# A change to a kernel

A Trainium2 kernel in raw Bass. Each change is traced through the code before it is run; then its result is given, and at the end why.

## The inputs

The reference program's inputs, by name, type and shape:

~~~text
L0_attn_x: float32 [4, 1024, 256]
L0_attn_Wq: float32 [256, 256]
L0_attn_Wk: float32 [256, 256]
L0_attn_Wv: float32 [256, 256]
L0_ffn_theta: float32 [256, 256]
L0_ffn_phi: float32 [256, 256]
L0_ffn_theta_noise: float32 [256, 256]
L0_ffn_phi_noise: float32 [256, 256]
L1_attn_w_qkv: float32 [3, 16, 16, 256]
L1_attn_w_o: float32 [256, 256]
L1_ffn_w1_w: float32 [1024, 256]
L1_ffn_w1_s: float32 [1024]
L1_ffn_w2_w: float32 [1024, 256]
L1_ffn_w2_s: float32 [1024]
L1_ffn_h1_w: float32 [1024, 1024]
L1_ffn_h1_s: float32 [1024]
L1_ffn_h2_w: float32 [1024, 1024]
L1_ffn_h2_s: float32 [1024]
L1_ffn_w3_w: float32 [256, 1024]
L1_ffn_w3_s: float32 [256]
~~~

## The kernel

This version passes the check below. Parts that the changes do not touch are left out, as marked.

~~~python
from contextlib import ExitStack
import concourse.bass as bass
import numpy as np
from concourse import mybir
B, S, D = 4, 1024, 256
HID = 1024
H, DK = 16, 16
P = 128
BANK = 512
KC = D // P
HC = HID // P
ST = S // P
HALF = 4
# ... lines 14 to 33 left out
SC1 = 1.0 / DK ** 0.5
G = 4
NST = 4
# ... lines 37 to 42 stand in the diff
PIECE = 512
TRIG_STEPS = 9
GRP = 4
NXA = 3
# ... lines 47 to 51 left out
def rows(w):
    return w.rearrange("(c p) n -> p c n", p=P)
def half_of(ap, b, half):
    return ap[b].rearrange("(t p) d -> p t d", p=P)[:, HALF * half:HALF * (half + 1), :]
# ... lines 56 to 58 left out
    def wait_ge(self, sem, value):
        if value > self.met.get(sem.name, 0):
            self.met[sem.name] = value
            self.e.wait_ge(sem, value)
class Ring:
    def __init__(self, banks):
        self.banks, self.turn, self.holder, self.bank, self.before = list(banks), 0, {}, {}, {}
    def take(self, unit):
        b = self.banks[self.turn % len(self.banks)]
        self.turn += 1
        self.bank[unit], self.before[unit], self.holder[b] = b, self.holder.get(b), unit
# ... lines 70 to 78 left out
    out, outs = [], []
# ... lines 80 to 90 left out
        side = [[] for _ in range(ST)]
# ... lines 92 to 134 left out
    out, outs, late = [], [], []
# ... lines 136 to 168 left out
def order_third():
# ... lines 170 to 175 left out
    first = {"tr3": "trlo3", "qk3": "qklo3"}
# ... lines 177 to 183 left out
    h0, h1 = proj(0, 0), proj(0, 1)
# ... lines 185 to 187 left out
    out += [("begin3",)]
    plan = {}
# ... lines 190 to 196 stand in the diff
            at([max(s0 - (36 if g % G else 25), -LEAD)], [("stack3", g, None)])
        at([s0 - 6, s0 - 5], [("best3", g), ("putmax3", g)])
        at([s0 + 7, s0 + NS + 3], [("unturn3", g, 0), ("unturn3", g, 1)])
    for b in range(B):
        s0, end = b * G * NS, (b + 1) * G * NS
        post = []
# ... lines 203 to 216 stand in the diff
                i, k0, width = MAXBLOCKS[ahead[1]]
                products += [("score3", *ahead, pair, side) for side in range(2)]
# ... lines 219 to 221 left out
        if 0 <= s < total and STEPS[s % NS][1] * P >= STEPS[s % NS][0] * BANK:
            units.append(("mask3", s))
        if 0 <= s - 2 < total:
# ... lines 225 to 255 stand in the diff
                out += side.pop(0)
        if more:
            out += [u for oc in range(GRP) for u in (("silu4", n + 1, oc), ("gate4", n + 1, oc))]
    out += [("last4", 2 * B - 1, t) for t in range(HALF)]
    return out + [("ostats4", 2 * B - 1), ("oapply4", 2 * B - 1), ("add4", 2 * B - 1), ("done4",)]
def sandwich(nc, x_in, wq0, wk0, wv0, theta, phi, theta_n, phi_n, wqkvT, woT, w1T, w2T, h1T, h2T,
# ... lines 262 to 268 stand in the diff
                group = GROUPS.get(unit[0], unit[0])
                count[group] = count.get(group, 0) + 1
                at[(name, "end") if unit == ("end",) else unit] = count[group]
                of_kind.setdefault(unit[0], []).append(unit)
# ... lines 273 to 280 stand in the diff
                ring1.take(unit)
        for unit in orders["second"]:
            if unit[0] in hands_back:
                ring2.take(unit)
        for unit in orders["third"]:
            if unit[0] == "begin3":
# ... lines 287 to 304 stand in the diff
            before = splits[n - 3] if n >= 3 else None
            return raw3[:, n % 3, :], done("pool", split_of[before[0]], *before[1:]) if before else (sem("start"), 0)
# ... lines 307 to 309 left out
        def sem(name):
            if name not in signals:
                signals[name] = ctx.enter_context(nc.semaphore(name.replace(" ", "_")))
            return signals[name]
        def done(engine, *unit):
            return sem(f"{engine} {GROUPS.get(unit[0], unit[0])}"), at[unit]
        def nth(engine, kind, n):
            if n >= 0 and kind in GROUPS:
                return done(engine, *of_kind[kind][n])
            return sem(f"{engine} {GROUPS.get(kind, kind)}"), max(n + 1, 0)
        def mark(engine, kind):
            return sem(f"{engine} {GROUPS.get(kind, kind)}"), 1
        def back(ring, unit):
            before = ring.before[unit]
            if before is None:
                return sem("start"), 0
            engine = hands_back[before[0]]
            if before[0] in ("tr3", "qk3") and before[1] == 0:
                engine = {"tr3": "dve trlo3", "qk3": "dve qklo3"}[before[0]]
            if engine == "all":
                engine = "dve trlo4" if fast_form["now"] else "act tr4"
            if before[0] == "dense4":
                return sem("act dense4"), GRP * (at[before[:-1]] - 1) + before[-1] + 1
            engine, _, kind = engine.partition(" ")
            return done(engine, *((kind,) + before[1:] if kind else before))
# ... lines 335 to 337 left out
            def up(self):
                self.n += 1
                return self.sem, 1
            def last(self):
                return self.sem, self.n
        def sb(where, name, shape, dt=f32):
            return where.enter_context(nc.sbuf_tensor(name, shape, dt))
        psum = ctx.enter_context(nc.psum_tensor("psum", [P, 8, BANK], f32))
# ... lines 346 to 354 left out
        shared = shared_xn[:, 0, :, :]
        xs = nc.dram_tensor("x_stream", (B, S, D), f32).ap()
# ... lines 357 to 360 left out
        weights = {"w1": w1T, "w2": w2T, "h1": h1T, "h2": h2T, "w3": w3T}
# ... lines 362 to 364 left out
            xT1 = [[sb(ph, f"xT0_{i}{k}", [P, KC, S], f32r) for k in ("hi", "lo")] for i in range(2)]
            qT = [[sb(ph, f"qT{i}_{k}", [P, KC, S], f32r) for k in ("hi", "lo")] for i in range(2)]
            wm = [sb(ph, f"wm_{k}", [P, KC, D], f32r) for k in ("hi", "lo")]
            v1 = [[sb(ph, f"v{i}_{k}", [P, ST, D], f32r) for k in ("hi", "lo")] for i in range(2)]
            raw1 = sb(ph, "raw", [P, 4, PIECE])
            prob = sb(ph, "prob", [P, 2, S])
            pT = [sb(ph, f"pT_{k}", [P, ST, P], f32r) for k in ("hi", "lo")]
            mx, nb, den, rden = [sb(ph, name, [P, 2]) for name in ("mx0", "nb0", "den0", "rden0")]
            w0 = [[sb(ph, f"w0{n}_{k}", [P, KC, D], f32r) for k in ("hi", "lo")] for n in range(3)]
# ... lines 374 to 377 left out
        with ExitStack() as ph:
            xn2 = sb(ph, "xn2", [P, 2, HALF, D])
            y2 = sb(ph, "y2", [P, 2, HALF, D])
            xT2 = [[sb(ph, f"xT1_{i}{k}", [P, KC, BANK], f32r) for k in ("hi", "lo")] for i in range(2)]
            sq = sb(ph, "sq", [P, 2, 2 * D])
            pw = sb(ph, "pw", [P, 2, HALF, D])
# ... lines 384 to 426 stand in the diff
        def flag_branch(e, w, tallies, emit):
            value = e.value_load(flag[0:1, 0:1], min_val=0, max_val=1)
# ... lines 429 to 438 left out
        def perform(order, does):
            for unit in orders[order]:
                if unit[0] in does:
                    does[unit[0]](*unit[1:])
        def barrier(e, w, name, *own):
            for wait in own:
                w.wait_ge(*wait)
            e.drain().then_inc(sem("layers"), 1)
            w.wait_ge(sem("layers"), 5 * at[(name, "end")])
        def tensor(e):
            w = Waits(e)
            def mm3(o, terms, start=True, stop=True):
                ops = [p for (lh, ll), (rh, rl) in terms for p in ((lh, rh), (lh, rl), (ll, rh))]
                for n, (l, r) in enumerate(ops):
                    m = e.matmul(o, l, r, start=start and n == 0, stop=stop and n == len(ops) - 1)
                return m
            def turn(bank, n, src):
                return e.transpose(psum[:, bank, n * P:(n + 1) * P], src, ident[:, :])
            w.wait_ge(sem("pool const"), 8)
            def tr1(b, h, c):
# ... lines 459 to 462 left out
                src = spare1 if (b, h) == (0, 1) else shared
# ... lines 464 to 545 left out
            perform("second", {"tr2": tr2, "tile2": tile2, "verdict": verdict, "end": lambda: barrier(e, w, "second")})
# ... lines 547 to 632 left out
            def wo3(b, h, t):
                u = ("wo3", b, h, t)
                w.wait_ge(*back(ring3, u))
                w.wait_ge(*done("pool", "otrsplit3", b, h, t))
                for n in range(2):
                    tok = slice(n * P, (n + 1) * P)
# ... lines 639 to 646 stand in the diff
                    engine, _, kind = split.partition(" ")
                    return done(engine, kind, *unit)
# ... lines 649 to 659 stand in the diff
                    w.wait_ge(sem(f"load {name}"), 16)
                    w.wait_ge(*back(ring4, u))
                    bank, cols, last = ring4.bank[u], slice(oc * P, (oc + 1) * P), (KC - 1, len(f.parts) - 1)
# ... lines 663 to 669 stand in the diff
                    kind = ("gate4", "dense4", "dense4")[layer]
                    if kind == "gate4":
                        nr = n * HC + c
                    else:
                        nr = (2 * n + layer - 1) * HC + c
# ... lines 675 to 695 stand in the diff
                    w.wait_ge(sem("load w3"), 16)
                    w.wait_ge(*back(ring4, u))
                    for c in range(HC):
                        w.wait_ge(*hidden(i, n, 2, c))
                        for k, h in enumerate(f.hid[i]):
# ... lines 701 to 707 stand in the diff
            w, own = Waits(e), Tally("act own")
            w.wait_ge(sem("pool const"), 8)
# ... lines 710 to 807 left out
            perform("second", {"tr2": tr2, "tile2": tile2, "root2": root2, "stats2": std("in", "stats2"),
                               "ostats2": std("out", "ostats2"), "stats2t": stats2t, "oapply2": oapply2,
                               "end": lambda: barrier(e, w, "second")})
# ... lines 811 to 858 left out
            def st3(s, pair, side):
# ... lines 860 to 863 left out
                e.activation(pr[:, 2 * (s % 3) + pair, side, 0:width], psum[:, ring3.bank["st3", s, pair, side], 0:width], ACT.Exp,
                             scale=SC1).then_inc(*mark("act", "st3"))
            def otr3(b, h, t):
                dst, free = raw_of(("otr3", b, h, t))
                w.wait_ge(*done("pe", "otr3", b, h, t))
                w.wait_ge(*free)
                e.activation(dst, psum[:, ring3.bank["otr3", b, h, t], :], ACT.Copy).then_inc(*mark("act", "otr3"))
            def wo3(b, h, t):
# ... lines 872 to 881 stand in the diff
                        return nth("pe", "last4", HALF * (n - 1) - 1) if n > 1 else (sem("start"), 0)
                    if layer == 1:
                        return nth("pe", "last4", HALF * n - 1) if n else (sem("start"), 0)
# ... lines 885 to 894 stand in the diff
                                 scale=f.sc["s1"][:, oc:oc + 1]).then_inc(*mark("act", "silu4"))
                def gate4(n, oc):
                    if f.fast:
# ... lines 898 to 901 left out
                        e.activation(f.hid[n % 2][0][:, oc, :], f.raw[:, k, :], ACT.Copy).then_inc(*mark("act", "gate4"))
                def dense4(n, layer, half):
                    i = (n + layer) % 2
                    for q in range(GRP):
# ... lines 906 to 911 stand in the diff
                            w.wait_ge(*raw_free(turns_["raw"]))
                            turns_["raw"] += 1
                            e.activation(f.raw[:, k, :], psum[:, bank, :], ACT.Gelu,
                                         scale=f.sc[("h1", "h2")[layer]][:, oc:oc + 1]).then_inc(*mark("act", "dense4"))
                            w.wait_ge(*nth("act", "dense4", nr))
                            w.wait_ge(*hidden_free(1 - i, n, layer + 1))
                            e.activation(f.hid[1 - i][0][:, oc, :], f.raw[:, k, :], ACT.Copy).then_inc(*mark("act", "dense4 hi"))
                        else:
# ... lines 920 to 926 stand in the diff
            if unit[0] == "gate4":
                raw_turns.append(("gate4 lo", unit[1] * HC + unit[2]))
# ... lines 929 to 932 left out
        def stack_rows(g, half):
            gl = g % G
            cols = slice(0, S) if half is None else slice(half * BANK, (half + 1) * BANK)
# ... lines 936 to 943 left out
        def vector(e):
            w, own = Waits(e), Tally("dve own")
            def moments_of(way, src, tiles=range(HALF)):
                stat, mv = moments[way][:2]
                first = own.n
                for t in tiles:
                    e.bn_stats(stat[:, t, :], src(t)).then_inc(*own.up())
                for t in tiles:
                    first += 1
                    w.wait_ge(own.sem, first)
                    m = e.bn_aggr(mv[:, t, :], stat[:, t, :])
                    if t < HALF - 1:
                        m.then_inc(*own.up())
                return m
# ... lines 958 to 972 left out
            def normalise(way, src, dst, tiles=range(HALF)):
                _, mv, _, rstd, _ = moments[way]
                for t in tiles:
                    m = e.tensor_scalar(dst(t), src(t), mv[:, t, 0:1], rstd[:, t:t + 1], ALU.subtract, ALU.mult)
                return m
            def low(kind, dst, src, hi):
                return e.tensor_tensor(dst, src, plain(hi), ALU.subtract).then_inc(*mark("dve", kind))
# ... lines 980 to 1186 left out
                e.scalar_tensor_tensor(mT[1][:, :], psum[0:4 * ST, ring3.bank["putmax3", g], 0:P], -1.0, plain(mT[0][:, :]), ALU.mult,
                                       ALU.subtract).then_inc(*mark("dve", "sendmax3"))
# ... lines 1189 to 1217 left out
            def oapply3(b, h, part):
# ... lines 1219 to 1221 left out
            def stats3t():
                w.wait_ge(sem("load shared3"), 16 * (2 * B - 1))
                w.wait_ge(*done("dve", "apply3", B - 1, 1, 1))
                moments_of("in", lambda t: shared[:, t, :]).then_inc(*own.up())
                guess("in", "stats3t")
# ... lines 1227 to 1253 stand in the diff
                        turns_["raw"] += 1
# ... lines 1255 to 1261 stand in the diff
                    if f.fast:
                        w.wait_ge(*done("act", "gate4", n, oc))
                        low("gate4 lo", f.hid[n % 2][1][:, oc, :], dst, f.hid[n % 2][0][:, oc, :])
                def dense4(n, layer, half):
                    if not f.fast:
                        return
                    for q in range(GRP):
                        oc = half * GRP + q
                        k, H = turns_["raw"] % 2, f.hid[(n + layer + 1) % 2]
                        turns_["raw"] += 1
                        w.wait_ge(*nth("act", "dense4 hi", (2 * n + layer) * HC + oc))
                        low("dense4 lo", H[1][:, oc, :], f.raw[:, k, :], H[0][:, oc, :])
                def last4(n, t):
# ... lines 1275 to 1277 left out
                    e.tensor_tensor(f.y[:, t, :], psum[:, ring4.bank["last4", n, t], 0:D], f.s3b[:, :],
                                    ALU.mult).then_inc(*mark("dve", "last4"))
                def ostats4(n):
                    w.wait_ge(*done("dve", "last4", n, HALF - 1))
                    w.wait_ge(*(done("dve", "oapply4", n - 1) if n else nth("dve", "oapply3", 4 * B - 1)))
                    moments_of("out", lambda t: f.y[:, t, :]).then_inc(*own.up())
                    guess("out", "ostats4")
# ... lines 1285 to 1291 stand in the diff
            if (b, h) == (0, 1):
                return sem("load xr"), 16
            return sem("load shared3"), 16 * (2 * b + h - 1)
        def gpsimd(e):
# ... lines 1296 to 1319 left out
            def add(kind, dst, y, *ready):
                for r in ready:
                    w.wait_ge(*r)
                e.tensor_tensor(dst, dst, y, ALU.add).then_inc(*mark("pool", kind))
# ... lines 1324 to 1359 left out
            def mask3(s):
# ... lines 1361 to 1364 left out
            def sendmax3(g):
                w.wait_ge(*done("act", "putmax3", g))
                w.wait_ge(*done("dve", "sendmax3", g))
                for side in range(2):
                    for k in range(2):
                        d = 64 * side + KR + k
                        e.dma_start(Qs[g % NST][d:d + 1, :, :].rearrange("o a (t q) -> o (a t) q", q=P).bitcast(f32),
# ... lines 1372 to 1390 stand in the diff
            w = Waits(e)
            def xload(n):
                e.dma_start(x[:, n * HALF:(n + 1) * HALF, :], half_of(x_in, *divmod(n, 2))).then_inc(sem(f"half {n}"), 16)
# ... lines 1394 to 1424 left out
                               "end": lambda: barrier(e, w, "second", *[(sem(f"half {n}"), 32) for n in range(2 * B)])})
# ... lines 1426 to 1443 left out
            def oload3(b, h):
# ... lines 1445 to 1449 left out
            def add3(b, h):
                w.wait_ge(*done("pool", "add3", b, h))
                e.dma_start(half_of(xs, b, h), xr[:, :, :]).then_inc(sem(f"half {2 * b + h}"), 16)
            def load3t():
# ... lines 1454 to 1483 stand in the diff
        block.scalar(scalar)
        block.vector(vector)
        block.gpsimd(gpsimd)
        block.sync(sync)
def kernel(**inputs):
# ... lines 1489 to 1491 left out
    wo = a["L1_attn_w_o"].T.reshape(2, 4, 2, DK, D).transpose(1, 0, 2, 3, 4).reshape(D, D)
# ... lines 1493 to 1504 left out
    for name, v in laid.items():
        v = np.ascontiguousarray(v)
        arrays[f"in_{name}"] = v
        args.append(nc.dram_tensor(f"in_{name}", v.shape, mybir.dt.from_np(v.dtype), kind="ExternalInput").ap())
    args.append(nc.dram_tensor("out_x", (B, S, D), f32, kind="ExternalOutput").ap())
# ... lines 1510 to 1512 left out
~~~

## The check

Each version is built for the chip and then run in the instruction-level simulator with its race detector on. The run must end, and the outputs must be finite and agree with the reference within bounds. A version can fail by a data race, a semaphore race, a deadlock, NaN or inf, wrong values, a read of memory that it has not written, or a refusal by the build. The simulator fills memory that was never written with NaN and refuses most reads of bytes that still belong to an earlier tile. The race detector takes semaphore waits and drains, with what follows from them, as order. Queue order serves between TensorE's matmuls and transposes, except in the row-tile case below; on another engine it does not order a compute instruction's write after an earlier compute instruction's read, whatever the distance. It also counts as data races, when nothing orders them, two engines on one PSUM bank and 32-partition quadrant, reads included; two matmuls from different row tiles of one tiling mode into one bank and quadrant; and two Pool instructions in which different Q7 cores both read or both write the same 16 partitions, the cores being counted from each operand's start partition. A wait on an engine's compute instruction covers its earlier compute instructions. Most reads of SBUF or PSUM bytes last written under another tensor's name are refused, padding included.

## Change 1, to the kernel above

~~~diff
--- before.py
+++ after.py
@@ -37,6 +37,8 @@
 STEPS = [(c, j) for c in range(S // BANK) for j in range(4 * (c + 1))]
 NS = len(STEPS)
 LEAD = NS + 5
+STEPS3 = B * G * NS
+SPLIT = STEPS3 - LEAD
 KR = 3 * DK
 VW = DK + 1
 VB = 2 * DK
@@ -190,7 +192,7 @@
     def at(steps, units):
         for step, unit in zip(steps, units, strict=True):
             plan.setdefault(step, []).append(unit)
-    total = B * G * NS
+    total = STEPS3
     for g in range(B * G):
         s0 = g * NS
         if g:
@@ -203,14 +205,20 @@
         for half in range(2):
             post += [("oload3", b, half), ("otr3", b, half, 0), ("wo3", b, half, 0), ("otr3", b, half, 2), ("wo3", b, half, 2),
                      ("begin ostats3", b, half), ("ostats3", b, half), ("oapply3", b, half, 0), ("oapply3", b, half, 1)]
-        at([end + n for n in (-4, -4, -2, -1, 0, 1, 2, 5, 6, 7, 4, 5, 6, 8, 9, 10, 13, 14)], post)
+        second = (7, 4, 5, 6, 8, 9, 10, 13, 14) if b + 1 < B else (7, 4, 6, 5, 7, 8, 9, 12, 13)
+        at([end + n for n in (-4, -4, -2, -1, 0, 1, 2, 5, 6, *second)], post)
         if b + 1 < B:
             at([s0 + n for n in (-14, -12, -11, -8, -7, -1, 0)], pre(b + 1, 0))
             at([s0 + n for n in (10, 11, 12, 13, 14, 15)], proj(b + 1, 0))
             at([s0 + n for n in (1, 9, 10, 11, 12, 16, 17)], pre(b + 1, 1))
             at([s0 + n for n in (18, 19, 20, 21, 22, 23)], proj(b + 1, 1))
-    at([total - 8, total - 5, total - 3], [("load3t",), ("stats3t",), ("apply3t",)])
+    at([total - 60, total - 56, total - 54], [("load3t",), ("stats3t",), ("apply3t",)])
+    at([total - 32], [("wload3",)])
+    rest = []
     for s in range(-LEAD, total + 18):
+        if s >= SPLIT:
+            rest.append([])
+        step = rest[-1] if rest else out
         products, units, ahead = [], [], divmod(s + LEAD, NS) if s + LEAD < total else None
         for pair in range(2):
             if ahead:
@@ -225,31 +233,53 @@
             units.append(("pv3", s - 2))
         finish, late = late, []
         for u in products + finish + units + plan.get(s, []):
-            out.append(u)
+            step.append(u)
             if u[0] in follow:
                 late.append((follow[u[0]], *u[1:]))
             if u[0] == "oapply3" and u[3]:
-                out.append(("add3", *u[1:3]))
+                step.append(("add3", *u[1:3]))
             if u[0] == "pv3":
                 c, j = STEPS[u[1] % NS]
                 if j == 4 * c + 3:
-                    out.append(("keep3", u[1] // NS, c))
-    return out + [("end",)]
-def order_fourth():
-    out = [("wload4",), ("tr4", 0, 0), ("trlo4", 0, 0), ("tr4", 0, 1), ("trlo4", 0, 1)]
-    out += [u for oc in range(GRP) for u in (("silu4", 0, oc), ("gate4", 0, oc))]
-    outs = []
-    for n in range(2 * B):
+                    step.append(("keep3", u[1] // NS, c))
+    return out, rest
+def order_fourth(rest):
+    out = [("wload4",), ("scales4",)]
+    gates = [u for oc in range(HC) for u in (("esilu4", 0, oc), ("gate4", 0, oc))]
+    steps, rest = rest[:LEAD], rest[LEAD:]
+    for k, units in enumerate(steps):
+        out += units
+        if k == 0:
+            out += [("tr4", 0, 0), ("trlo4", 0, 0), ("tr4", 0, 1), ("trlo4", 0, 1)]
+        else:
+            out.append(gates.pop(0))
+    out += gates
+    def ahead(n):
+        return [[("stats4", n)], [("apply4", n)],
+                [("tr4", n, 0), ("trlo4", n, 0), ("tr4", n, 1), ("trlo4", n, 1)], []]
+    side = ahead(1)
+    for layer in range(2):
+        for half in range(2):
+            for c in range(HC):
+                if rest:
+                    units = rest.pop(0)
+                    out += units + [("h2load",)] * (("pv3", STEPS3 - 1) in units)
+                    if not rest:
+                        out += [("w3load",), ("xload4", 0), ("end3",)]
+                out.append(("part4", 0, layer, half, c))
+            out.append(("dense4", 0, layer, half))
+            out += side.pop(0)
+    out += [u for oc in range(GRP) for u in (("silu4", 1, oc), ("gate4", 1, oc))]
+    for n in range(1, 2 * B):
         more = n + 1 < 2 * B
         if more:
             out.append(("xload4", n + 1))
-        if n:
-            out += [("last4", n - 1, t) for t in range(HALF)]
-            outs = [("ostats4", n - 1), ("oapply4", n - 1), ("add4", n - 1)]
+        out += [("last4", n - 1, t) for t in range(HALF)]
+        outs = [("ostats4", n - 1), ("oapply4", n - 1), ("add4", n - 1)]
         for oc in range(GRP, HC):
             out += [("silu4", n, oc), ("gate4", n, oc)]
-        side = [("stats4", n + 1), ("apply4", n + 1), ("tr4", n + 1, 0), ("trlo4", n + 1, 0), ("tr4", n + 1, 1), ("trlo4", n + 1, 1)] if more else []
-        side = [side[:1], side[1:2] + outs[:1], side[2:] + outs[1:], []]
+        side = ahead(n + 1) if more else [[], [], [], []]
+        side = [side[0], side[1] + outs[:1], side[2] + outs[1:], []]
         for layer in range(2):
             for half in range(2):
                 out.append(("dense4", n, layer, half))
@@ -262,7 +292,8 @@
              w3T, s1, s2, sh1, sh2, s3, out):
     ctx = ExitStack()
     with ctx:
-        orders = {"first": order_first(), "second": order_second(), "third": order_third(), "fourth": order_fourth()}
+        third, rest = order_third()
+        orders = {"first": order_first(), "second": order_second(), "third": third, "fourth": order_fourth(rest)}
         count, at, of_kind = {}, {}, {}
         for name in orders:
             for unit in orders[name]:
@@ -273,8 +304,8 @@
         hands_back = {"tr1": "dve", "fold1": "dve", "qk1": "dve", "val1": "dve", "turn1": "dve", "weigh1": "act",
                       "tr2": "dve trlo2", "tile2": "act", "tr3": "act", "qk3": "act", "val3": "act",
                       "st3": "act", "putmax3": "dve sendmax3", "unturn3": "dve attn3", "otr3": "act", "wo3": "act",
-                      "max3": "dve", "tr4": "all", "silu4": "act", "gate4": "dve", "dense4": "act", "last4": "dve"}
-        ring1, ring2, ring3, ring4 = Ring(range(4, 8)), Ring([*range(1, 8), 0]), Ring(range(2, 8)), Ring([*range(1, 8), 0])
+                      "max3": "dve", "keep3": "dve", "tr4": "all", "esilu4": "dve", "silu4": "act", "gate4": "dve", "dense4": "act", "last4": "dve"}
+        ring1, ring2, ring3, ring4 = Ring(range(4, 8)), Ring([*range(1, 8), 0]), Ring(range(2, 8)), Ring(range(4))
         pairs3 = Ring((0, 2))
         for unit in orders["first"]:
             if unit[0] in hands_back:
@@ -287,18 +318,24 @@
                 ring3.banks, ring3.turn = [4, 5, 6], 0
             if unit[0] == "max3":
                 pairs3.take(unit)
-            elif unit[0] in hands_back:
+            elif unit[0] in hands_back and unit[0] != "keep3":
                 ring3.take(unit)
+        ring4.holder = {bank: pairs3.holder[bank // 2 * 2] for bank in range(4)}
         for unit in orders["fourth"]:
-            if unit[0] == "dense4":
+            if unit[0] == "end3":
+                ring4.holder.update({**{bank: ring3.holder[bank] for bank in (4, 5, 6)}, 7: ("keep3", B * G - 1, 1)})
+                ring4.banks = list(range(8))
+            elif unit[0] == "dense4" and unit[1] or unit[0] == "part4" and unit[4] == 0:
                 for k in range(GRP):
-                    ring4.take((*unit, k))
-            elif unit[0] in hands_back:
+                    ring4.take(("dense4", *unit[1:4], k))
+            elif unit[0] in ("tr4", "esilu4", "silu4", "gate4", "last4"):
                 ring4.take(unit)
+            elif unit[0] in hands_back and unit[0] not in ("dense4", "keep3"):
+                ring3.take(unit)
         last_st3 = {s: max((("st3", s, *head) for head in HEADS), key=at.get) for s in range(B * G * NS)}
         def stacked(g):
             return sem(f"stacked {g % NST}"), 16 * 12 * (g // NST + 1 + (g % NST == 0))
-        splits = [u for u in orders["third"] if u[0] in ("tr3", "qk3", "otr3") and (u[0] == "otr3" or u[1])]
+        splits = [u for u in orders["third"] + orders["fourth"] if u[0] in ("tr3", "qk3", "otr3") and (u[0] == "otr3" or u[1])]
         split_of = {"tr3": "trsplit3", "qk3": "qksplit3", "otr3": "otrsplit3"}
         def raw_of(unit):
             n = splits.index(unit)
@@ -384,43 +421,56 @@
             cnt = sb(ph, "cnt", [P, 1])
         early.close()
         with ExitStack() as ph:
+            nat = [[sb(ph, f"{m}_{k}", [P, 2, S], f32r) for k in ("hi", "lo")] for m in "qk"]
+            wa = [sb(ph, f"wqkv_{k}", [P, KC, 3 * D], f32r) for k in ("hi", "lo")]
+            xT3 = [sb(ph, f"xT2_{k}", [P, KC, BANK], f32r) for k in ("hi", "lo")]
+            stacks = [[sb(ph, f"{m}s{i}", [P, 2, S], f32r) for m in "QK"] for i in range(NST)]
+            pr = sb(ph, "pr", [P, 6, 2, BANK])
+            va = [sb(ph, f"va{i}", [P, ST, H * VW + VB - VW]) for i in (1, 0)][::-1]
+            later = sb(ph, "later", [P, BANK])
+            masked = sb(ph, "masked", [P, 4, BANK], bf16)
             attn = sb(ph, "attn", [P, ST, D])
-            flat = attn[:, :, :].rearrange("p t d -> p (t d)")
-            y3 = attn[:, :, :].rearrange("p (h t) d -> p h t d", h=2)
-            xT3 = [sb(ph, f"xT2_{k}", [P, KC, BANK], f32r) for k in ("hi", "lo")]
-            nat = [[sb(ph, f"{m}_{k}", [P, 2, S], f32r) for k in ("hi", "lo")] for m in "qk"]
-            va = [sb(ph, f"va{i}", [P, ST, H * VW + VB - VW]) for i in range(2)]
-            Qs = [sb(ph, f"Qs{i}", [P, 2, S], f32r) for i in range(NST)]
-            Ks = [sb(ph, f"Ks{i}", [P, 2, S], f32r) for i in range(NST)]
-            pr = sb(ph, "pr", [P, 6, 2, BANK])
+            aT = [sb(ph, f"aT_{k}", [P, KC, 2 * P], f32r) for k in ("hi", "lo")]
+            wo = [sb(ph, f"wo_{k}", [P, KC, D], f32r) for k in ("hi", "lo")]
+            raw3 = sb(ph, "raw3", [P, 3, BANK])
+            oT = sb(ph, "oT", [P, BANK])
+            xr = sb(ph, "xr3", [P, HALF, D])
             mxs = sb(ph, "mxs", [P, 2, 2, 2, 2, ST])
             mT = [sb(ph, f"mT_{k}", [2 * 2 * ST, P], f32r) for k in ("hi", "lo")]
-            oT = sb(ph, "oT", [P, BANK])
-            aT = [sb(ph, f"aT_{k}", [P, KC, 2 * P], f32r) for k in ("hi", "lo")]
-            xr = sb(ph, "xr3", [P, HALF, D])
-            raw3 = sb(ph, "raw3", [P, 3, BANK])
             rd4 = sb(ph, "rd4", [P, HALF * 4])
-            later = sb(ph, "later", [P, BANK])
-            masked = sb(ph, "masked", [P, 4, BANK], bf16)
-            wa = [sb(ph, f"wqkv_{k}", [P, KC, 3 * D], f32r) for k in ("hi", "lo")]
-            wo = [sb(ph, f"wo_{k}", [P, KC, D], f32r) for k in ("hi", "lo")]
+            xa_1 = sb(ph, "xa1", [P, HALF, D])
+            sc = {name: sb(ph, f"sc{name}", [P, HC]) for name in ("s1", "s2", "h1", "h2", "minus s1")}
+            s3b = sb(ph, "s3b", [P, D])
+        Qs, Ks = zip(*stacks)
+        flat = attn[:, :, :].rearrange("p t d -> p (t d)")
+        y3 = attn[:, :, :].rearrange("p (h t) d -> p h t d", h=2)
         raw_wa = flat[:, 0:KC * 3 * D].rearrange("p (c n) -> p c n", c=KC)
         raw_wo = flat[:, KC * 3 * D:].rearrange("p (c n) -> p c n", c=KC)
         class Fourth:
             def __init__(self, fast):
                 tag, dt = ("f", f32r) if fast else ("g", f32)
                 self.fast, self.parts = fast, ("hi", "lo") if fast else ("all",)
+                shape = {name: [P, w.shape[0] // P, w.shape[1]] for name, w in weights.items()}
+                pad = va[0].shape[1] * va[0].shape[2] - 2 * KC * BANK
                 with ExitStack() as ph:
-                    self.xn = sb(ph, f"xn4{tag}", [P, HALF, D])
-                    self.y = sb(ph, f"y4{tag}", [P, HALF, D])
-                    self.xa = sb(ph, f"xa{tag}", [P, NXA, HALF, D])
-                    self.sc = {name: sb(ph, f"{tag}sc{name}", [P, HC]) for name in ("s1", "s2", "h1", "h2")}
-                    self.s3b = sb(ph, f"{tag}s3b", [P, D])
-                    self.W = {name: sb(ph, f"{tag}W{name}", [P, w.shape[0] // P, w.shape[1]], dt) for name, w in weights.items()}
-                    self.xT = [sb(ph, f"{tag}xT_{k}", [P, 2, KC, BANK], dt) for k in self.parts]
-                    self.hid = [[sb(ph, f"{tag}h{i}_{k}", [P, HC, BANK], dt) for k in self.parts] for i in range(2)]
-                    self.sil = sb(ph, f"{tag}sil", [P, 2, BANK])
-                    self.raw = sb(ph, f"{tag}raw", [P, 2, BANK])
+                    def tile(name, *of, dt=f32):
+                        return sb(ph, tag + name, [P, *of], dt)
+                    self.W = {name: sb(ph, f"{tag}W{name}", shape[name], dt) for name in ("h1", "w1", "w2")}
+                    self.sil = tile("sil", 2, BANK)
+                    self.hid = [[tile(f"h{i}_{k}", HC, BANK, dt=dt) for k in ("hi", "lo")] for i in range(2)]
+                    self.W["h2"] = sb(ph, f"{tag}Wh2", shape["h2"], dt)
+                    tile("pad_h2", pad)
+                    even = [tile(f"xTe_{k}", KC, BANK, dt=dt) for k in ("hi", "lo")]
+                    tile("pad_xT", pad)
+                    self.raw = tile("raw", 2, BANK)
+                    tile("pad_raw", BANK)
+                    odd = [tile(f"xTo_{k}", KC, BANK, dt=dt) for k in ("hi", "lo")]
+                    self.y = tile("y4", HALF, D)
+                    xa_2 = tile("xa2", HALF, D)
+                    self.W["w3"] = sb(ph, f"{tag}Ww3", shape["w3"], dt)
+                    self.xa = (tile("xa0", HALF, D), xa_1, xa_2)
+                self.hid = [t[:len(self.parts)] for t in self.hid]
+                self.xT, self.sc, self.s3b = list(zip(even, odd))[:len(self.parts)], sc, s3b
         forms = {fast: Fourth(fast) for fast in (False, True)}
         def heads_rows(r):
             return r.rearrange("p (h w) -> p h w", w=DK)
@@ -639,8 +689,9 @@
                     m = mm3(psum[:, ring3.bank[u], n * D:(n + 1) * D], [((aT[0][:, k, tok], aT[1][:, k, tok]), (wo[0][:, k, :], wo[1][:, k, :]))
                                                             for k in range(KC)])
                 m.then_inc(*mark("pe", "wo3"))
-            perform("third", {"tr3": tr3, "qk3": qk3, "val3": val3, "begin3": begin3, "score3": score3, "putmax3": putmax3, "st3": st3,
-                              "pv3": pv3, "unturn3": unturn3, "otr3": otr3, "wo3": wo3, "end": lambda: barrier(e, w, "third")})
+            thirds = {"tr3": tr3, "qk3": qk3, "val3": val3, "begin3": begin3, "score3": score3, "putmax3": putmax3, "st3": st3,
+                      "pv3": pv3, "unturn3": unturn3, "otr3": otr3, "wo3": wo3}
+            perform("third", thirds)
             def fourth(f):
                 split = "dve trlo4" if f.fast else "act tr4"
                 def ready4(*unit):
@@ -649,11 +700,9 @@
                 def tr4(n, c):
                     u = ("tr4", n, c)
                     w.wait_ge(*back(ring4, u))
-                    if n:
-                        w.wait_ge(*done("dve", "apply4", n))
-                    src = f.xn[:, :, :] if n else shared
+                    w.wait_ge(*(done("dve", "apply4", n) if n else done("dve", "apply3t")))
                     for t in range(HALF):
-                        m = turn(ring4.bank[u], t, src[:, t, c * P:(c + 1) * P])
+                        m = turn(ring4.bank[u], t, shared[:, t, c * P:(c + 1) * P])
                     m.then_inc(*mark("pe", "tr4"))
                 def gated(kind, name, n, oc):
                     u = (kind, n, oc)
@@ -663,7 +712,7 @@
                     for c in range(KC):
                         w.wait_ge(*ready4(n, c))
                         for k, xT in enumerate(f.xT):
-                            m = e.matmul(psum[:, bank, :], f.W[name][:, c, cols], xT[:, n % 2, c, :], start=(c, k) == (0, 0),
+                            m = e.matmul(psum[:, bank, :], f.W[name][:, c, cols], xT[n % 2][:, c, :], start=(c, k) == (0, 0),
                                          stop=(c, k) == last)
                     m.then_inc(*mark("pe", kind))
                 def hidden(i, n, layer, c):
@@ -675,21 +724,23 @@
                     if f.fast:
                         return nth("dve", f"{kind} lo", nr)
                     return nth("dve", "gate4", nr) if kind == "gate4" else nth("act", "dense4", nr)
-                def dense4(n, layer, half):
+                def part4(n, layer, half, c):
                     i, name = (n + layer) % 2, ("h1", "h2")[layer]
                     w.wait_ge(sem(f"load {name}"), 16)
                     ocs, last = range(half * GRP, (half + 1) * GRP), (HC - 1, len(f.parts) - 1)
-                    for c in range(HC):
-                        w.wait_ge(*hidden(i, n, layer, c))
-                        for q, oc in enumerate(ocs):
-                            u = ("dense4", n, layer, half, q)
-                            if c == 0:
-                                w.wait_ge(*back(ring4, u))
-                            for k, h in enumerate(f.hid[i]):
-                                m = e.matmul(psum[:, ring4.bank[u], :], f.W[name][:, c, oc * P:(oc + 1) * P], h[:, c, :],
-                                             start=(c, k) == (0, 0), stop=(c, k) == last)
-                            if c == HC - 1:
-                                m.then_inc(*mark("pe", "dense4"))
+                    w.wait_ge(*hidden(i, n, layer, c))
+                    for q, oc in enumerate(ocs):
+                        u = ("dense4", n, layer, half, q)
+                        if c == 0:
+                            w.wait_ge(*back(ring4, u))
+                        for k, h in enumerate(f.hid[i]):
+                            m = e.matmul(psum[:, ring4.bank[u], :], f.W[name][:, c, oc * P:(oc + 1) * P], h[:, c, :],
+                                         start=(c, k) == (0, 0), stop=(c, k) == last)
+                        if c == HC - 1:
+                            m.then_inc(*mark("pe", "dense4"))
+                def dense4(n, layer, half):
+                    for c in range(HC if n else 0):
+                        part4(n, layer, half, c)
                 def last4(n, t):
                     u = ("last4", n, t)
                     i, tok, last = n % 2, slice(t * P, (t + 1) * P), (HC - 1, len(f.parts) - 1)
@@ -701,7 +752,8 @@
                             m = e.matmul(psum[:, ring4.bank[u], 0:D], h[:, c, tok], f.W["w3"][:, c, :], start=(c, k) == (0, 0),
                                          stop=(c, k) == last)
                     m.then_inc(*mark("pe", "last4"))
-                perform("fourth", {"tr4": tr4, "silu4": lambda n, oc: gated("silu4", "w1", n, oc),
+                perform("fourth", {**thirds, "tr4": tr4, "silu4": lambda n, oc: gated("silu4", "w1", n, oc), "part4": part4,
+                                   "esilu4": lambda n, oc: gated("esilu4", "w1", n, oc),
                                    "gate4": lambda n, oc: gated("gate4", "w2", n, oc), "dense4": dense4, "last4": last4})
             flag_branch(e, w, [], fourth)
         def scalar(e):
@@ -872,10 +924,10 @@
                 w.wait_ge(*done("pe", "wo3", b, h, t))
                 e.activation(y3[:, h, t:t + 2, :], psum[:, ring3.bank["wo3", b, h, t], :].rearrange("p (t d) -> p t d", t=2),
                              ACT.Copy).then_inc(*mark("act", "wo3"))
-            perform("third", {"weights3": weights3, "tr3": tr3, "qk3": qk3, "val3": val3, "stack3": stack3,
-                              "putmax3": putmax3, "st3": st3, "otr3": otr3, "wo3": wo3, "end": lambda: barrier(e, w, "third")})
+            thirds = {"weights3": weights3, "tr3": tr3, "qk3": qk3, "val3": val3, "stack3": stack3,
+                      "putmax3": putmax3, "st3": st3, "otr3": otr3, "wo3": wo3}
+            perform("third", thirds)
             def fourth(f):
-                w.wait_ge(sem("load scales"), 16 * 5)
                 turns_ = {"raw": 0}
                 def hidden_free(i, n, layer):
                     if layer == 0:
@@ -885,10 +937,19 @@
                     return nth("pe", "dense4", (2 * n + 1) * HC - 1)
                 def tr4(n, c):
                     w.wait_ge(*done("pe", "tr4", n, c))
+                    if n == 1:
+                        w.wait_ge(*done("pool", "add3", B - 1, 1))
                     if n > 1:
                         w.wait_ge(*done("pe", "gate4", n - 2, HC - 1))
-                    e.activation(f.xT[0][:, n % 2, c, :], psum[:, ring4.bank["tr4", n, c], :], ACT.Copy).then_inc(*mark("act", "tr4"))
+                    e.activation(f.xT[0][n % 2][:, c, :], psum[:, ring4.bank["tr4", n, c], :], ACT.Copy).then_inc(*mark("act", "tr4"))
+                def esilu4(n, oc):
+                    w.wait_ge(*done("pe", "esilu4", n, oc))
+                    w.wait_ge(*mark("dve", "scales4"))
+                    w.wait_ge(*nth("dve", "gate4", n * HC + oc - 2))
+                    e.activation(f.sil[:, oc % 2, :], psum[:, ring4.bank["esilu4", n, oc], :], ACT.Exp,
+                                 scale=f.sc["minus s1"][:, oc:oc + 1]).then_inc(*mark("act", "esilu4"))
                 def silu4(n, oc):
+                    w.wait_ge(sem("load scales"), 16 * 5)
                     w.wait_ge(*done("pe", "silu4", n, oc))
                     w.wait_ge(*nth("dve", "gate4", n * HC + oc - 2))
                     e.activation(f.sil[:, oc % 2, :], psum[:, ring4.bank["silu4", n, oc], :], ACT.Silu,
@@ -906,6 +967,7 @@
                         oc = half * GRP + q
                         nr = (2 * n + layer) * HC + oc
                         bank = ring4.bank["dense4", n, layer, half, q]
+                        w.wait_ge(sem("load scales"), 16 * 5)
                         w.wait_ge(*nth("pe", "dense4", nr))
                         if f.fast:
                             k = turns_["raw"] % 2
@@ -920,7 +982,7 @@
                             w.wait_ge(*hidden_free(1 - i, n, layer + 1))
                             e.activation(f.hid[1 - i][0][:, oc, :], psum[:, bank, :], ACT.Gelu,
                                          scale=f.sc[("h1", "h2")[layer]][:, oc:oc + 1]).then_inc(*mark("act", "dense4"))
-                perform("fourth", {"tr4": tr4, "silu4": silu4, "gate4": gate4, "dense4": dense4})
+                perform("fourth", {**thirds, "tr4": tr4, "esilu4": esilu4, "silu4": silu4, "gate4": gate4, "dense4": dense4})
             flag_branch(e, w, [own], fourth)
         raw_turns = []
         for unit in orders["fourth"]:
@@ -1227,27 +1289,41 @@
             def apply3t():
                 w.wait_ge(*done("pool", "stats3t"))
                 normalise("in", lambda t: shared[:, t, :], lambda t: shared[:, t, :]).then_inc(*mark("dve", "apply3t"))
-            perform("third", {"weights3": weights3, "begin stats3": begin_stats3, "stats3": stats3, "apply3": apply3, "trlo3": trlo3, "qklo3": qklo3, "best3": best3, "max3": max3, "sendmax3": sendmax3, "keep3": keep3, "attn3": attn3,
-                              "begin ostats3": begin_ostats3, "ostats3": ostats3, "oapply3": oapply3, "stats3t": stats3t, "apply3t": apply3t,
-                              "end": lambda: barrier(e, w, "third")})
+            thirds = {"weights3": weights3, "begin stats3": begin_stats3, "stats3": stats3, "apply3": apply3, "trlo3": trlo3,
+                      "qklo3": qklo3, "best3": best3, "max3": max3, "sendmax3": sendmax3, "keep3": keep3, "attn3": attn3,
+                      "begin ostats3": begin_ostats3, "ostats3": ostats3, "oapply3": oapply3, "stats3t": stats3t,
+                      "apply3t": apply3t}
+            perform("third", thirds)
             def fourth(f):
-                w.wait_ge(sem("load scales"), 16 * 5)
                 turns_ = {"raw": 0}
                 def stats4(n):
                     w.wait_ge(sem(f"load xa{n % NXA}"), 16 * (n // NXA + 1))
                     w.wait_ge(*(done("dve", "apply4", n - 1) if n > 1 else done("dve", "apply3t")))
-                    moments_of("in", lambda t: f.xa[:, n % NXA, t, :]).then_inc(*own.up())
+                    moments_of("in", lambda t: f.xa[n % NXA][:, t, :]).then_inc(*own.up())
                     guess("in", "stats4")
                 def apply4(n):
                     w.wait_ge(*done("pool", "stats4", n))
-                    if n > 1:
-                        w.wait_ge(*done("pe", "tr4", n - 1, 1))
-                    normalise("in", lambda t: f.xa[:, n % NXA, t, :], lambda t: f.xn[:, t, :]).then_inc(*mark("dve", "apply4"))
+                    w.wait_ge(*done("pe", "tr4", n - 1, 1))
+                    normalise("in", lambda t: f.xa[n % NXA][:, t, :], lambda t: shared[:, t, :]).then_inc(*mark("dve", "apply4"))
                 def trlo4(n, c):
                     if f.fast:
                         w.wait_ge(*done("act", "tr4", n, c))
-                        low("trlo4", f.xT[1][:, n % 2, c, :], psum[:, ring4.bank["tr4", n, c], :], f.xT[0][:, n % 2, c, :])
+                        low("trlo4", f.xT[1][n % 2][:, c, :], psum[:, ring4.bank["tr4", n, c], :], f.xT[0][n % 2][:, c, :])
+                def scales4():
+                    w.wait_ge(sem("load scales"), 16 * 5)
+                    e.tensor_scalar(f.sc["minus s1"][:, :], f.sc["s1"][:, :], -1.0, None, ALU.mult).then_inc(*mark("dve", "scales4"))
+                def esilu4(n, oc):
+                    t, bank = f.sil[:, oc % 2, :], ring4.bank["esilu4", n, oc]
+                    w.wait_ge(*done("act", "esilu4", n, oc))
+                    e.tensor_scalar(t, t, 1.0, None, ALU.add).then_inc(*own.up())
+                    w.wait_ge(*own.last())
+                    e.reciprocal(t, t).then_inc(*own.up())
+                    w.wait_ge(*own.last())
+                    e.scalar_tensor_tensor(t, psum[:, bank, :], f.sc["s1"][:, oc:oc + 1], t, ALU.mult,
+                                           ALU.mult).then_inc(*mark("dve", "esilu4"))
                 def gate4(n, oc):
+                    if n == 0:
+                        w.wait_ge(*done("dve", "max3", B * G - 1, NS - 1, 1))
                     if f.fast:
                         k = turns_["raw"] % 2
                         dst, free = f.raw[:, k, :], raw_free(turns_["raw"])
@@ -1255,7 +1331,7 @@
                     else:
                         dst, free = f.hid[n % 2][0][:, oc, :], (nth("pe", "last4", HALF * (n - 1) - 1) if n > 1 else (sem("start"), 0))
                     w.wait_ge(*done("pe", "gate4", n, oc))
-                    w.wait_ge(*done("act", "silu4", n, oc))
+                    w.wait_ge(*(done("act", "silu4", n, oc) if n else done("dve", "esilu4", n, oc)))
                     w.wait_ge(*free)
                     e.scalar_tensor_tensor(dst, psum[:, ring4.bank["gate4", n, oc], :], f.sc["s2"][:, oc:oc + 1],
                                            f.sil[:, oc % 2, :], ALU.mult, ALU.mult).then_inc(*mark("dve", "gate4"))
@@ -1285,7 +1361,7 @@
                 def oapply4(n):
                     w.wait_ge(*done("pool", "ostats4", n))
                     normalise("out", lambda t: f.y[:, t, :], lambda t: f.y[:, t, :]).then_inc(*mark("dve", "oapply4"))
-                perform("fourth", {"stats4": stats4, "apply4": apply4, "trlo4": trlo4, "gate4": gate4, "dense4": dense4, "last4": last4,
+                perform("fourth", {**thirds, "scales4": scales4, "esilu4": esilu4, "stats4": stats4, "apply4": apply4, "trlo4": trlo4, "gate4": gate4, "dense4": dense4, "last4": last4,
                                    "ostats4": ostats4, "oapply4": oapply4})
             flag_branch(e, w, [own], fourth)
         def load3_done(b, h):
@@ -1372,19 +1448,15 @@
                                     mT[k][2 * ST * side:2 * ST * (side + 1), :].bitcast(f32)).then_inc(sem(f"m_sent{g % NST}"), 16)
             def add3(b, h):
                 add("add3", xr[:, :, :], y3[:, h, :, :], done("dve", "oapply3", b, h, 1), (sem("load xr"), 16 * (2 * b + h + 2)))
-            perform("third", {"weights3": weights3, "stats3": stats3, "ostats3": ostats3, "mask3": mask3, "trsplit3": trsplit3, "qksplit3": qksplit3, "otrsplit3": otrsplit3,
-                              "sendmax3": sendmax3, "add3": add3,
-                              "stats3t": lambda: newton("in", "stats3t", done("dve", "stats3t")),
-                              "end": lambda: barrier(e, w, "third")})
+            thirds = {"weights3": weights3, "stats3": stats3, "ostats3": ostats3, "mask3": mask3, "trsplit3": trsplit3,
+                      "qksplit3": qksplit3, "otrsplit3": otrsplit3, "sendmax3": sendmax3, "add3": add3,
+                      "stats3t": lambda: newton("in", "stats3t", done("dve", "stats3t"))}
+            perform("third", thirds)
             def fourth(f):
-                def wload4():
-                    if f.fast:
-                        for name, src in weights.items():
-                            e.dma_start(f.W[name][:, :, :], rows(src)).then_inc(sem(f"load {name}"), 16)
                 def add4(n):
-                    add("add4", f.xa[:, n % NXA, :, :], f.y[:, :, :], done("dve", "oapply4", n),
+                    add("add4", f.xa[n % NXA][:, :, :], f.y[:, :, :], done("dve", "oapply4", n),
                         (sem(f"load xa{n % NXA}"), 16 * (n // NXA + 1)))
-                perform("fourth", {"wload4": wload4, "stats4": lambda n: newton("in", "stats4", done("dve", "stats4", n)),
+                perform("fourth", {**thirds, "stats4": lambda n: newton("in", "stats4", done("dve", "stats4", n)),
                                    "ostats4": lambda n: newton("out", "ostats4", done("dve", "ostats4", n)), "add4": add4})
             flag_branch(e, w, [own], fourth)
         def sync(e):
@@ -1454,30 +1526,45 @@
                 w.wait_ge(sem("half 0"), 48)
                 w.wait_ge(*done("pe", "tr3", B - 1, 1, 1))
                 e.dma_start(shared, half_of(xs, 0, 0)).then_inc(sem("load shared3"), 16)
-            perform("third", {"weights3": weights3, "load3": load3, "stack3": stack3, "oload3": oload3, "add3": add3,
-                              "load3t": load3t,
-                              "end": lambda: barrier(e, w, "third", *[(sem(f"half {n}"), 48) for n in range(2 * B)])})
+            def load_weights(name):
+                e.dma_start(forms[False].W[name][:, :, :], rows(weights[name])).then_inc(sem(f"load {name}"), 16)
+            def wload3():
+                for g in range((B - 1) * G, B * G):
+                    w.wait_ge(*stacked(g))
+                w.wait_ge(*done("pe", "val3", B - 1, 1, 2))
+                for name in ("w1", "w2", "h1"):
+                    load_weights(name)
+                e.dma_start(s3b[:, :], s3.to_broadcast([P, D])).then_inc(sem("load scales"), 16)
+                for name, vec in (("s1", s1), ("s2", s2), ("h1", sh1), ("h2", sh2)):
+                    e.dma_start(sc[name][:, :], vec).then_inc(sem("load scales"), 16)
+            thirds = {"weights3": weights3, "load3": load3, "stack3": stack3, "oload3": oload3, "add3": add3, "load3t": load3t,
+                      "wload3": wload3}
+            perform("third", thirds)
             def fourth(f):
                 def xload4(n):
                     k = n % NXA
+                    w.wait_ge(sem(f"half {n}"), 48)
+                    if n == 0:
+                        w.wait_ge(sem(f"half {2 * B - 1}"), 48)
+                    if n == 2:
+                        w.wait_ge(*done("pe", "wo3", B - 1, 1, 2))
                     if n >= NXA:
                         w.wait_ge(sem(f"stored {k}"), 16 * (n // NXA))
-                    e.dma_start(f.xa[:, k, :, :], half_of(xs, *divmod(n, 2))).then_inc(sem(f"load xa{k}"), 16)
-                def wload4():
-                    xload4(0)
-                    for name, vec in (("s1", s1), ("s2", s2), ("h1", sh1), ("h2", sh2)):
-                        e.dma_start(f.sc[name][:, :], vec).then_inc(sem("load scales"), 16)
-                    e.dma_start(f.s3b[:, :], s3.to_broadcast([P, D])).then_inc(sem("load scales"), 16)
-                    if not f.fast:
-                        for name, src in weights.items():
-                            e.dma_start(f.W[name][:, :, :], rows(src)).then_inc(sem(f"load {name}"), 16)
+                    e.dma_start(f.xa[k][:, :, :], half_of(xs, *divmod(n, 2))).then_inc(sem(f"load xa{k}"), 16)
+                def h2load():
+                    w.wait_ge(*done("pe", "pv3", STEPS3 - 1))
+                    load_weights("h2")
+                def w3load():
+                    w.wait_ge(sem(f"half {2 * B - 1}"), 48)
+                    load_weights("w3")
                 def add4(n):
                     w.wait_ge(*done("pool", "add4", n))
-                    e.dma_start(half_of(out, *divmod(n, 2)), f.xa[:, n % NXA, :, :]).then_inc(sem(f"stored {n % NXA}"), 16)
+                    e.dma_start(half_of(out, *divmod(n, 2)), f.xa[n % NXA][:, :, :]).then_inc(sem(f"stored {n % NXA}"), 16)
                 def done4():
                     for k in range(NXA):
                         w.wait_ge(sem(f"stored {k}"), 16 * len(range(k, 2 * B, NXA)))
-                perform("fourth", {"wload4": wload4, "xload4": xload4, "add4": add4, "done4": done4})
+                perform("fourth", {**thirds, "wload4": lambda: xload4(1), "xload4": xload4, "h2load": h2load, "w3load": w3load, "add4": add4,
+                                   "done4": done4})
             flag_branch(e, w, [], fourth)
         block = ctx.enter_context(nc.Block())
         block.tensor(tensor)
~~~

### Trace

1. Hunks in order.
- `STEPS3`, `SPLIT`: NS = 4+8 = 12, LEAD = 17, STEPS3 = 192, SPLIT = 175.
- `order_third`: last-batch post steps shift; `load3t/stats3t/apply3t` move to 132/136/138; `wload3` at 160; steps 175..209 (35 lists) go to `rest`; `("end",)` is dropped.
- `order_fourth(rest)`: interleaves `rest` with n=0 work (`esilu4`, `gate4`, `part4`), adds `scales4`, `h2load`, `w3load`, `end3`.
- Rings: ring4 on banks 0-3, then 0-7 after `end3`.
- SBUF: third-phase tiles reordered, `Fourth` laid over them, new `xa_1`, `sc`, `s3b`; `xn` replaced by `shared`.
- All engines: `thirds` replayed in `fourth`, the third barrier removed.
- Sync: all weights load into `forms[False].W`; Pool's `wload4` is removed.

2. Space. Third scope in bytes: nat 32768, wa 12288, xT3 8192, stacks 65536, pr 24576, va 2×8×287×4 = 18368, later 2048, masked 4096, attn 8192, aT 4096, wo 4096, raw3 6144, oT 2048, xr 4096; these end at 196544. mxs 512, mT 1024, rd4 64, xa1 4096, sc 160, s3b 1024 bring it to 203424. The old fast `Fourth` summed to 20640 + 90112 (W) + 16384 + 65536 + 8192 = 200864 from the same base. The peak grows by 2560 bytes. The base allocations are left out, so the total cannot be formed.

3. Overlay offsets. pad = 2296 − 2048 = 248 elements = 992 bytes.
- Wh1 0-32768 = nat; Ww1, Ww2 to 49152 = wa and xT2_hi; sil to 53248 = xT2_lo.
- hid0 hi 53248-69632 = Qs0, Ks0; hid0 lo = stack 1; hid1 hi = stack 2; hid1 lo = stack 3, ending 118784.
- Wh2 118784-151552 = pr and va1; xTe from 152544 = va0; raw 161728-165824 = later and half of masked.
- xTo 167872 = attn; y4 176064 = aT; xa2 = wo; Ww3 184256-192448 = raw3, oT; xa0 = xr.
`xa_1`, `sc`, `s3b` lie above 196544, clear of every `Fourth` tile.

4. Names of the weights. The only remaining weight DMA is `e.dma_start(forms[False].W[name][:, :, :], rows(weights[name]))`, which writes `gWw1`, `gWh1` and so on. TensorE in `gated` reads `f.W[name][:, c, cols]`; for `f = forms[True]` that is `fWw1`, a separate `nc.sbuf_tensor` of dtype f32r at the same address. The removed Pool `wload4` (`if f.fast: e.dma_start(f.W[name]...`) was the writer under the `f` names. The Trainium skill, "DMA: Bandwidth & Descriptors", states that a float32r destination always casts and needs the GpSimd queue, which fits that removed block. Does anything now write `fWw1` before `esilu4` (0,0)? The printed `gpsimd` and `sync` tables hold no such unit. In the fast branch the first read of `fWw1` meets bytes last written as `gWw1`, which the check refuses. In the slow branch the names match. The value of `flag` is set in lines that are left out.

5. Order of `wload3`. It overwrites nat, wa, xT2_hi after `stacked(12..15)` and `done("pe","val3",3,1,2)`. `stack3` 15 is planned at 180−36 = 144 and batch-3 projections at 96+10..23, so all are issued before 160. PE's wait covers its earlier `qk3` reads. The waits cannot cycle.

6. ring4 on banks 0-3. Takes: tr4(0,0) bank 0, tr4(0,1) bank 1, esilu4 0 bank 2, gate4 0 bank 3, and so on; 18 takes in the first stretch. Holders start from the last `max3` of each pair. The last `ahead` is s = 174 (174+17 = 191); if `follow` (left out) delays `max3` by a step, the final `max3` units land in `rest[0]`, in the fourth order, where `elif unit[0] in hands_back and unit[0] not in ("dense4","keep3")` would give them a ring3 bank and no `pairs3` entry. The line deciding that is left out. `done("dve","max3",15,11,1)` resolves either way.

7. Even `xT` over va0. ACT `tr4` for n=0 waits only on PE `tr4`. Batch 3 uses `va[1]` if indexed by b%2, so va0 was last read by `pv3` up to step 145 on PE, which precedes PE's `tr4`(0,0); that wait covers them. For n=1, `done("pool","add3",3,1)` covers attn, since `add3` waits on `oapply3`.

8. `gate4` n=0, slow form: writes `hid[0][0]` = Qs0, Ks0, used by g=12 (`st3` steps 144-155, PE), all before PE `gate4`, which DVE waits on. `sendmax3` 12 fed those `st3`. Closed by `done("pe","gate4",n,oc)`.

9. `gate4` n=0, fast form: DVE writes `f.raw[:, k, :]` = `later` and `masked[:, 0:2]`, from step 176 onward. `mask3` runs for masked steps up to 191 in the same stretch; `later` and `masked` are third-phase tiles whose use is in lines left out. If they serve the `score3` maximum only, the new `max3` wait covers them. `low("gate4 lo", f.hid[0][1]...)` writes stack 1 = g=13 (steps 156-167), finished before 175 on PE. `dense4`(0,0,0) writes hid1 = stacks 2 and 3; g=15's `st3` ends at step 191, the last of the 17 first steps, before any `part4`. The stacks are covered through `nth("pe","dense4",nr)`.

10. Remaining `rest`: 18 lists, steps 192-209. Eight pop in layer 0 half 0, eight in half 1, two in layer 1 half 0. `pv3` 191 is at step 193, so `h2load` follows it and waits on it; pr's ACT writes precede that read. `part4`(0,0,0,0) takes turns 18-21, banks 2,3,0,1. `tr4`(1,·) follows `dense4`(0,1,0), after `add3`(3,1) at step 205. `end3` comes at c=1 of layer 1 half 0, at turn 30, so the next takes are banks 6, 7, held by ring3's last unit on bank 6, `otr3`(3,1,2), and `keep3`(15,1). Each ring4 `back` names a unit earlier in the order.

11. DMA counts. `wload4` loads xa1 (`load xa1` 16), `xload4` 0 loads xa0 after `half 7` ≥ 48, `xload4` 2 after PE `wo3`(3,1,2). n=3 waits `stored 0` ≥ 16 and gives 32 = 16×(3//3+1). `load scales` reaches 80 from five DMAs and is waited only at 80. `w3load` waits `half 7` ≥ 48, which follows `add3`, `oapply3`, `wo3`, `otrsplit3`, hence raw3's last use.

12. `esilu4`. ACT reads the bank, DVE reads it after `done("act","esilu4")`; sil reuse waits `gate4` oc−2, and oc 0's write over xT2_lo follows PE `esilu4`. The DVE chain has `own.last()` waits, one PSUM input. sil = s1·p/(1+exp(−s1·p)) equals Silu; an overflow needs s1·p below about −88.

13. Weighing. The slow form shows consistent waits, counts and offsets throughout. The one fault shown by printed lines is step 4: the fast form reads `fWw1` with no writer under that name, certain on every schedule once that branch runs, at `esilu4`(0,0). Ahead of it stand the open space total and the f32r matmul operand filled by an f32 DMA, on which the builder's behaviour is unknown. The forecast is a refused read of bytes held under another tensor's name, with a pass if the flag selects the slow form.

Verdict before the run: it reads memory that it has not written, or goes out of bounds (chance of passing: 36 in 100).

### Result

The version read memory that it had not written, or went out of bounds.

~~~text
RuntimeError: Attempt to read data for sbuf tensor fWw1 (id: 127) accessed memory that's potentially conflicting with
  - gWw1 (line 381, 
~~~

## Trying a fix

Step 4 found it: the read of `fWw1` (id 127) meets bytes of `gWw1`; the message is cut there. `w2`, `h1`, `h2` and `w3` share the slip. Each form needs its own writer after the branch; Pool's casting DMA keeps the fast form's dtype.

~~~diff
--- before.py
+++ after.py
@@ -1365,4 +1365,20 @@
                                    "ostats4": ostats4, "oapply4": oapply4})
             flag_branch(e, w, [own], fourth)
+        def weight_loads(e, w, f):
+            def load(*names):
+                for name in names:
+                    e.dma_start(f.W[name][:, :, :], rows(weights[name])).then_inc(sem(f"load {name}"), 16)
+            def wload4():
+                for g in range((B - 1) * G, B * G):
+                    w.wait_ge(*stacked(g))
+                w.wait_ge(*done("pe", "val3", B - 1, 1, 2))
+                load("w1", "w2", "h1")
+            def h2load():
+                w.wait_ge(*done("pe", "pv3", STEPS3 - 1))
+                load("h2")
+            def w3load():
+                w.wait_ge(sem(f"half {2 * B - 1}"), 48)
+                load("w3")
+            return {"wload4": wload4, "h2load": h2load, "w3load": w3load}
         def load3_done(b, h):
             if (b, h) == (0, 1):
@@ -1457,5 +1473,6 @@
                     add("add4", f.xa[n % NXA][:, :, :], f.y[:, :, :], done("dve", "oapply4", n),
                         (sem(f"load xa{n % NXA}"), 16 * (n // NXA + 1)))
-                perform("fourth", {**thirds, "stats4": lambda n: newton("in", "stats4", done("dve", "stats4", n)),
+                loads = weight_loads(e, w, f) if f.fast else {}
+                perform("fourth", {**thirds, **loads, "stats4": lambda n: newton("in", "stats4", done("dve", "stats4", n)),
                                    "ostats4": lambda n: newton("out", "ostats4", done("dve", "ostats4", n)), "add4": add4})
             flag_branch(e, w, [own], fourth)
@@ -1527,12 +1544,5 @@
                 w.wait_ge(*done("pe", "tr3", B - 1, 1, 1))
                 e.dma_start(shared, half_of(xs, 0, 0)).then_inc(sem("load shared3"), 16)
-            def load_weights(name):
-                e.dma_start(forms[False].W[name][:, :, :], rows(weights[name])).then_inc(sem(f"load {name}"), 16)
             def wload3():
-                for g in range((B - 1) * G, B * G):
-                    w.wait_ge(*stacked(g))
-                w.wait_ge(*done("pe", "val3", B - 1, 1, 2))
-                for name in ("w1", "w2", "h1"):
-                    load_weights(name)
                 e.dma_start(s3b[:, :], s3.to_broadcast([P, D])).then_inc(sem("load scales"), 16)
                 for name, vec in (("s1", s1), ("s2", s2), ("h1", sh1), ("h2", sh2)):
@@ -1552,10 +1562,9 @@
                         w.wait_ge(sem(f"stored {k}"), 16 * (n // NXA))
                     e.dma_start(f.xa[k][:, :, :], half_of(xs, *divmod(n, 2))).then_inc(sem(f"load xa{k}"), 16)
-                def h2load():
-                    w.wait_ge(*done("pe", "pv3", STEPS3 - 1))
-                    load_weights("h2")
-                def w3load():
-                    w.wait_ge(sem(f"half {2 * B - 1}"), 48)
-                    load_weights("w3")
+                loads = {} if f.fast else weight_loads(e, w, f)
+                def wload4():
+                    xload4(1)
+                    if not f.fast:
+                        loads["wload4"]()
                 def add4(n):
                     w.wait_ge(*done("pool", "add4", n))
@@ -1564,5 +1573,5 @@
                     for k in range(NXA):
                         w.wait_ge(sem(f"stored {k}"), 16 * len(range(k, 2 * B, NXA)))
-                perform("fourth", {**thirds, "wload4": lambda: xload4(1), "xload4": xload4, "h2load": h2load, "w3load": w3load, "add4": add4,
+                perform("fourth", {**thirds, **loads, "wload4": wload4, "xload4": xload4, "add4": add4,
                                    "done4": done4})
             flag_branch(e, w, [], fourth)
~~~

Every weight is now written under the name that TensorE reads, once per branch, so each load semaphore still reaches 16. The overwrite waits move with the DMAs, and every wait names a unit earlier in the common order. No space is added. The new risk is Pool standing at `h2load` and `w3load`; the larger one is a second fault in the overlaid tiles or the left-out lines that this first refusal hid. A pass is more likely than not. Chance of passing: 66 in 100.

The patched version passed the check.

The run confirms the cause for the form that `flag` selects. The other form's loads were not shown to run, and nothing was run on a chip. It is a cure: each form writes the tensors it reads. The patch gives up the early start of the `w1`, `w2` and `h1` loads, from step 160 to the branch before step 175, in both forms. Opening the branch earlier would be another place to mend.

## Why change 1 failed

The check's statement gives the rule: most reads of SBUF or PSUM bytes last written under another tensor's name are refused, even at the same address. Before the change Pool's `wload4` loaded the fast form's tensors and the one on sync, under `if not f.fast`, the slow form's. Harm on a chip is unsettled: nothing printed shows what a matmul makes of uncast f32 read as float32r.

The trace in hindsight. Step 4 decided it, by the real cause.

Step 2 is false at "20640 + 90112": `xn` 4096, `y` 4096, `xa` 12288, `sc` 128 and `s3b` 1024 give 21632. The old total is 201856, not 200864, and growth is 1568, not 2560. Step 9 is false at "from step 176 onward": step 176 is followed by `esilu4` (0, 0), and `gate4` (0, 0) follows step 177.

The first result settles that the build accepted the space and that the fast form ran. Steps 6, 7 and 9 rested on left-out lines (`follow`, the `va` index, the readers of `later` and `masked`). The patched version's pass shows no second fault in the form that ran.

To carry over. When a load is hoisted out of a branch whose forms allocate separate tensors over the same SBUF bytes, check for each form that the name and dtype it reads are the ones the load writes. A casting DMA, as to a float32r destination from f32, has to be issued from GpSimd.
